# A change to a kernel

A Trainium2 kernel in raw Bass. Each change is traced through the code before it is run; then its result is given, and at the end why.

## The inputs

From the reference program:

~~~python
kernel_name = 'mk_seq_preln_d1_jaxref_r8_e4fd31'
_drawn_inputs = setup_inputs
def setup_inputs(seed: int=0):
    np.random.seed(seed)
    _w = jnp.asarray
    def _L0_attn_setup():
        import jax, jax.numpy as jnp
        import numpy as np
        HIDDEN = 256
        NUM_HEADS = 16
        HEAD_DIM = 128
        WINDOW = 128
        ROPE_THETA = 10000.0
        B, L = (1, 512)
        def _apply_rotary(x, cos, sin):
            d2 = x.shape[-1] // 2
            x1, x2 = (x[..., :d2], x[..., d2:])
            return jnp.concatenate([x1 * cos - x2 * sin, x2 * cos + x1 * sin], axis=-1)
        key = jax.random.key(seed)
        k0, k1, k2, k3, k4 = jax.random.split(key, 5)
        s = 1.0 / np.sqrt(HIDDEN)
        return {'hidden_states': jax.random.normal(k0, (B, L, HIDDEN), dtype=jnp.float32), 'wq': jax.random.normal(k1, (HIDDEN, NUM_HEADS * HEAD_DIM), dtype=jnp.float32) * s, 'wk': jax.random.normal(k2, (HIDDEN, NUM_HEADS * HEAD_DIM), dtype=jnp.float32) * s, 'wv': jax.random.normal(k3, (HIDDEN, NUM_HEADS * HEAD_DIM), dtype=jnp.float32) * s, 'wo': jax.random.normal(k4, (NUM_HEADS * HEAD_DIM, HIDDEN), dtype=jnp.float32) * s}
    _L0_attn_in = _L0_attn_setup()
    def _L0_ffn_setup():
        import jax, jax.numpy as jnp
        import numpy as np
        EPS = 1e-08
        def _bit_quant(w):
            scale = jnp.maximum(jnp.mean(jnp.abs(w)), EPS)
            w_ternary = jnp.clip(jnp.round(w / scale), -1.0, 1.0)
            return w + jax.lax.stop_gradient(w_ternary - w)
        key = jax.random.key(seed)
        k = jax.random.split(key, 5)
        emb, dff = (256, 1024)
        B, S = (4, 256)
        x = jax.random.normal(k[0], (B, S, emb), dtype=jnp.float32)
        w1 = jax.random.normal(k[1], (dff, emb), dtype=jnp.float32) * 0.02
        b1 = jax.random.normal(k[2], (dff,), dtype=jnp.float32) * 0.02
        w2 = jax.random.normal(k[3], (emb, dff), dtype=jnp.float32) * 0.02
        b2 = jax.random.normal(k[4], (emb,), dtype=jnp.float32) * 0.02
        return {'x': x, 'w1': w1, 'b1': b1, 'w2': w2, 'b2': b2}
    _L0_ffn_in = _L0_ffn_setup()
    _d = {'L0_attn_hidden_states': _L0_attn_in['hidden_states'], 'L0_attn_wq': _L0_attn_in['wq'], 'L0_attn_wk': _L0_attn_in['wk'], 'L0_attn_wv': _L0_attn_in['wv'], 'L0_attn_wo': _L0_attn_in['wo'], 'L0_ffn_w1': _L0_ffn_in['w1'], 'L0_ffn_b1': _L0_ffn_in['b1'], 'L0_ffn_w2': _L0_ffn_in['w2'], 'L0_ffn_b2': _L0_ffn_in['b2']}
    _x0 = _d['L0_attn_hidden_states']
    _d['L0_attn_hidden_states'] = jax.random.normal(jax.random.fold_in(jax.random.key(seed), 1), (1, 1024, 256), dtype=_x0.dtype)
    del _x0
    return _d
def setup_inputs(seed=0):
    import zlib
    import numpy as np
    out = dict(_drawn_inputs(seed))
    spreads = {}
    factors = {'L0_ffn_b1': 42.62, 'L0_ffn_b2': 64.0}
    for name, (base, spread) in spreads.items():
        noise = np.random.default_rng([zlib.crc32(name.encode()), seed]).standard_normal(out[name].shape)
        drawn = base * np.exp(spread * noise) if base else spread * noise
        out[name] = jnp.asarray(drawn.astype(out[name].dtype))
    for name, factor in factors.items():
        out[name] = (out[name] * factor).astype(out[name].dtype)
    return out
~~~

## The kernel

This version passes the check below.

~~~python
from contextlib import ExitStack
import concourse.bass as bass
from concourse import mybir
P = 128
ALU = mybir.AluOpType
ACT = mybir.ActivationFunctionType
AX = mybir.AxisListType
F32 = mybir.dt.float32
F32R = mybir.dt.float32r
BIG = 3.4028234663852886e38
def preln_block_kernel(nc, x, wq, wk, wv, wo, w1t, b1, w2t, b2, cos_t, sin_t, in_prev, mask_t, ident, out):
    T, D = x.shape
    HD = P
    HEADS = wq.shape[1] // HD
    PAIRS = HEADS // 2
    NT = T // P
    KD = D // P
    F = w1t.shape[1]
    NF = F // P
    HALF = T // 2
    SCALE = float(HD) ** -0.5
    EPS_LN = 1e-5
    EPS_Q = 1e-8
    NW = D * F
    CHUNKS = 4 * HEADS
    STEPS = 4 * HEADS
    assert T == 1024 and D == 256 and F == 1024
    with ExitStack() as ctx:
        def sb(name, shape, dt=F32):
            return ctx.enter_context(nc.sbuf_tensor(name, shape, dt))
        def bank(name):
            return ctx.enter_context(nc.psum_tensor(name, [P, 512], F32))
        def sem(name):
            return ctx.enter_context(nc.semaphore(name))
        xres = sb("xres", [P, NT, D])
        xnorm = sb("xnorm", [P, NT, D])
        xT_hi = sb("xT_hi", [P, KD, T], F32R)
        xT_lo = sb("xT_lo", [P, KD, T], F32R)
        qk_raw = [sb(f"qk_raw{a}", [P, 2, KD, HD]) for a in range(2)]
        qk_hi = [sb(f"qk_hi{a}", [P, 2, KD, HD], F32R) for a in range(2)]
        qk_lo = [sb(f"qk_lo{a}", [P, 2, KD, HD], F32R) for a in range(2)]
        v_raw = sb("v_raw", [P, KD, 2 * HD])
        v_hi = sb("v_hi", [P, KD, 2 * HD], F32R)
        v_lo = sb("v_lo", [P, KD, 2 * HD], F32R)
        o_raw = sb("o_raw", [P, 2, D])
        o_hi = [sb(f"o_hi{i}", [P, 2, D], F32R) for i in range(2)]
        o_lo = [sb(f"o_lo{i}", [P, 2, D], F32R) for i in range(2)]
        turn = [sb(f"turn{i}", [P, 512]) for i in range(4)]
        by_sin = [sb(f"by_sin{i}", [P, 512]) for i in range(2)]
        swapped = [sb(f"swapped{i}", [P, 512]) for i in range(2)]
        cos_sb = sb("cos_sb", [P, T])
        sin_sb = sb("sin_sb", [P, T])
        in_prev_sb = sb("in_prev_sb", [P, P], mybir.dt.int32)
        mask_sb = sb("mask_sb", [P, 2, P])
        nothing = sb("nothing", [P, P])
        no_prev = sb("no_prev", [P, P])
        ident_sb = sb("ident_sb", [P, P])
        probs = [sb(f"probs{i}", [P, 2, P]) for i in range(2)]
        negmax = sb("negmax", [P, 2, 2])
        rowsum = sb("rowsum", [P, 2, 2])
        rinv = sb("rinv", [P, 2, 2])
        probsT = sb("probsT", [P, 2, 2, P])
        v_sb = sb("v_sb", [P, NT, 2 * HD])
        gT_hi = sb("gT_hi", [P, NF, T], F32R)
        gT_lo = sb("gT_lo", [P, NF, T], F32R)
        def rot_hi(head, w):
            return gT_hi[:, 2 * (head % 2) + w]
        def rot_lo(head, w):
            return gT_lo[:, 2 * (head % 2) + w]
        def oT_hi(head):
            return gT_hi[:, 4 + head % 4]
        def oT_lo(head):
            return gT_lo[:, 4 + head % 4]
        w1_raw = sb("w1_raw", [P, KD * F])
        w2_raw = sb("w2_raw", [P, NF * D])
        w1_sb = sb("w1_sb", [P, KD, F], F32R)
        w2_sb = sb("w2_sb", [P, NF, D], F32R)
        b1_sb = sb("b1_sb", [P, NF])
        b2_sb = sb("b2_sb", [P, D])
        stats = sb("stats", [P, NT, 6])
        mv = sb("mv", [P, NT, 2])
        rstd = sb("rstd", [P, NT])
        var_eps = sb("var_eps", [P, NT])
        minus_half = sb("minus_half", [P, NT])
        mean_ones = sb("mean_ones", [P, P])
        abs_sum = sb("abs_sum", [P, 2, 4])
        mean_abs = sb("mean_abs", [P, 2])
        thr = sb("thr", [P, 2, 2])
        final = xnorm
        PR = [bank(f"PR{i}") for i in range(2)]
        SC = [bank(f"SC{i}") for i in range(2)]
        PT = bank("PT")
        OT = bank("OT")
        VO = [bank(f"VO{i}") for i in range(2)]
        x_in = [sem(f"x_in{i}") for i in range(4)]
        sin_in = [sem(f"sin_in{i}") for i in range(2)]
        cos_in = [sem(f"cos_in{i}") for i in range(2)]
        mask_in = sem("mask_in")
        ident_in = sem("ident_in")
        bias_in = sem("bias_in")
        w12_in = sem("w12_in")
        qk_in = [sem(f"qk_in{a}") for a in range(2)]
        v_in = sem("v_in")
        o_in = sem("o_in")
        swap_in = [sem(f"swap_in{i}") for i in range(2)]
        consts_set = sem("consts_set")
        nothing_set = sem("nothing_set")
        no_prev_set = sem("no_prev_set")
        bn_done = sem("bn_done")
        aggr_done = sem("aggr_done")
        var_ready = sem("var_ready")
        rstd_ready = sem("rstd_ready")
        xn_ready = sem("xn_ready")
        xt_ready = sem("xt_ready")
        xt_hi_done = sem("xt_hi_done")
        xt_lo_done = sem("xt_lo_done")
        qkhi_done = sem("qkhi_done")
        qklo_done = sem("qklo_done")
        vhi_done = sem("vhi_done")
        vlo_done = sem("vlo_done")
        ohi_done = sem("ohi_done")
        olo_done = sem("olo_done")
        proj_done = sem("proj_done")
        cos_done = sem("cos_done")
        sin_done = sem("sin_done")
        rot_done = sem("rot_done")
        rothi_done = sem("rothi_done")
        rotlo_done = sem("rotlo_done")
        scores_done = sem("scores_done")
        merged = sem("merged")
        negmax_done = sem("negmax_done")
        exp_done = sem("exp_done")
        rinv_done = sem("rinv_done")
        scaled = sem("scaled")
        pt_done = sem("pt_done")
        pt_masked = sem("pt_masked")
        pv_done = sem("pv_done")
        othi_done = sem("othi_done")
        otlo_done = sem("otlo_done")
        v_done = sem("v_done")
        v_copied = sem("v_copied")
        wo_done = sem("wo_done")
        wo_added = sem("wo_added")
        abs_done = sem("abs_done")
        mean_done = sem("mean_done")
        mean_read = sem("mean_read")
        thr_done = sem("thr_done")
        below_done = sem("below_done")
        tern_done = sem("tern_done")
        h_done = sem("h_done")
        gelu_done = sem("gelu_done")
        ghi_done = [sem("ghi_dve"), sem("ghi_act")]
        glo_done = sem("glo_done")
        b2_added = sem("b2_added")
        y_done = sem("y_done")
        fin_done = sem("fin_done")
        out_done = sem("out_done")
        LP = STEPS - 8
        def step(n):
            if n < LP:
                return n // 4, n % 4
            s = n - LP
            return 2 * PAIRS - 2 + s // 2 % 2, 2 * (s // 4) + s % 2
        def chunk(m):
            if m < LP:
                return m // 4, m % 4
            s = m - LP
            return 2 * PAIRS - 2 + s // 2 % 2, 2 * (s // 4) + s % 2
        step_of = {step(n): n for n in range(STEPS)}
        chunk_of = {chunk(m): m for m in range(CHUNKS)}
        def fills(n):
            if n >= LP:
                e = 4 * PAIRS
                return ((("v", e - 3),), (("v", e - 2),), (("v", e - 1),), (("o", e - 8),), (("o", e - 7),),
                        (("o", e - 4), ("o", e - 3)), (("o", e - 6),), (("o", e - 5),))[n - LP]
            if n < 2:
                return (("v", n + 2),)
            p, s = n // 8, n % 8
            if s == 7:
                return (("v", 4 * p + 4),)
            if s < 3:
                return (("v", 4 * p + s + 1),) if p > 0 else ()
            return (("o", 4 * p + s - 7),) if p > 0 else ()
        in_banks = [("v", 0), ("v", 1)] + [f for n in range(STEPS) for f in fills(n)]
        in_banks += [("o", 4 * PAIRS - 2), ("o", 4 * PAIRS - 1)]
        o_at = {i: at for at, i in enumerate(i for kind, i in in_banks if kind == "o")}
        def before_in_bank(kind, i):
            at = in_banks.index((kind, i))
            earlier = [f for f in in_banks[:at] if f[1] % 2 == i % 2]
            return earlier[-1] if earlier else None
        def ot_bank(n):
            return VO[n % 2] if 2 <= n <= 5 else OT
        def half_of(c):
            return slice((c // 2) * HALF, (c // 2 + 1) * HALF)
        MEANS_AT = 20
        BELOW_AT = 25
        PIECES = 8
        def piece(k, i):
            w = (w1_raw, w2_raw)[k][:] if i is None else (w1_raw, w2_raw)[k][:, i * 512:(i + 1) * 512]
            d = (w1_sb, w2_sb)[k][:].rearrange("p a b -> p (a b)")[:, i * 512:(i + 1) * 512]
            return w, d
        hb = [PR[0], PR[1], SC[0], SC[1]]
        yb = [VO[0], VO[1], SC[0], SC[1], VO[0], VO[1], PT, OT]
        xt_banks = {(0, 0): SC, (0, 1): SC, (1, 0): PR, (1, 1): [PT, OT]}
        block = ctx.enter_context(nc.Block())
        @block.sync
        def _(sp):
            xv = x.rearrange("(t p) d -> p t d", p=P)
            ov = out.rearrange("(t p) d -> p t d", p=P)
            def load_head(head):
                a = head % 2
                for w, src in ((0, wq), (1, wk)):
                    s = src.rearrange("(k p) n -> p k n", p=P)
                    sp.dma_start(qk_raw[a][:, w], s[:, :, head * HD:(head + 1) * HD]).then_inc(qk_in[a], 16)
            def load_v(pair):
                s = wv.rearrange("(k p) n -> p k n", p=P)
                sp.dma_start(v_raw[:], s[:, :, pair * 2 * HD:(pair + 1) * 2 * HD]).then_inc(v_in, 16)
            def load_o(pair):
                s = wo[pair * 2 * HD:(pair + 1) * 2 * HD, :].rearrange("(a p) n -> p a n", p=P)
                sp.dma_start(o_raw[:], s).then_inc(o_in, 16)
            def load_table(half, table):
                hs = slice(half * HALF, (half + 1) * HALF)
                if table is cos_sb:
                    sp.dma_start(cos_sb[:, hs], cos_t[:, hs]).then_inc(cos_in[half], 16)
                else:
                    for to, fr in ((0, HD // 2), (HD // 2, 0)):
                        sp.dma_start(sin_sb[to:to + HD // 2, hs], sin_t[fr:fr + HD // 2, hs]).then_inc(sin_in[half], 16)
            def load_w12(i):
                if i < 4:
                    fs = slice(i * F // 4, (i + 1) * F // 4)
                    sp.dma_start(w1_raw[:].rearrange("p (k f) -> p k f", k=KD)[:, :, fs],
                                 w1t.rearrange("(k p) f -> p k f", p=P)[:, :, fs]).then_inc(w12_in, 16)
                else:
                    fs = slice((i - 4) * NF // 4, (i - 3) * NF // 4)
                    sp.dma_start(w2_raw[:].rearrange("p (f n) -> p f n", f=NF)[:, fs],
                                 w2t.rearrange("(f p) n -> p f n", p=P)[:, fs]).then_inc(w12_in, 16)
            def swap(m):
                sp.wait_ge(sin_done, m + 1)
                for to, fr in ((0, HD // 2), (HD // 2, 0)):
                    sp.dma_start(swapped[m % 2][to:to + HD // 2, :],
                                 by_sin[m % 2][fr:fr + HD // 2, :]).then_inc(swap_in[m % 2], 16)
            for i in range(2):
                sp.dma_start(xres[:, 2 * i:2 * i + 2], xv[:, 2 * i:2 * i + 2]).then_inc(x_in[i], 16)
            load_head(0)
            sp.dma_start(ident_sb[:], ident).then_inc(ident_in, 16)
            for i in range(2, 4):
                sp.dma_start(xres[:, 2 * i:2 * i + 2], xv[:, 2 * i:2 * i + 2]).then_inc(x_in[i], 16)
            load_table(0, sin_sb)
            load_v(0)
            load_table(0, cos_sb)
            load_table(1, sin_sb)
            load_head(1)
            load_table(1, cos_sb)
            sp.dma_start(in_prev_sb[:], in_prev).then_inc(mask_in, 16)
            sp.dma_start(mask_sb[:].rearrange("p b q -> p (b q)"), mask_t).then_inc(mask_in, 16)
            swap(0)
            swap(1)
            sp.wait_ge(qklo_done, 1)
            load_head(2)
            swap(2)
            swap(3)
            sp.wait_ge(vlo_done, 1)
            load_v(1)
            sp.wait_ge(qklo_done, 2)
            load_head(3)
            load_o(0)
            for n in range(STEPS - 4):
                p, s = n // 8, n % 8
                swap(n + 4)
                if 1 <= n <= 8:
                    load_w12(n - 1)
                if n == 10:
                    sp.dma_start(b1_sb[:], b1).then_inc(bias_in, 16)
                    sp.dma_start(b2_sb[:], b2.rearrange("(a d) -> a d", a=1).broadcast_to([P, D])).then_inc(bias_in, 16)
                if s == 3 and p < PAIRS - 2:
                    sp.wait_ge(qklo_done, 2 * p + 3)
                    load_head(2 * p + 4)
                if s == 7 and p < PAIRS - 2:
                    sp.wait_ge(qklo_done, 2 * p + 4)
                    load_head(2 * p + 5)
                if s == 5 and p < PAIRS - 2:
                    sp.wait_ge(vlo_done, p + 2)
                    load_v(p + 2)
                if s == 1 and p > 0:
                    sp.wait_ge(olo_done, p)
                    load_o(p)
            pieces = [(0, 2), (2, 4), (4, 6), (6, 7), (7, 8)]
            for t0, t1 in pieces:
                sp.wait_ge(fin_done, t1)
                sp.dma_start(ov[:, t0:t1], final[:, t0:t1]).then_inc(out_done, 16)
            sp.wait_ge(out_done, 16 * len(pieces))
        @block.tensor
        def _(pe):
            mm = nc.tensor.matmul
            def transpose_x(ln, half):
                banks = xt_banks[ln, half]
                if ln == 0 and half == 1:
                    pe.wait_ge(xt_lo_done, 2)
                if ln == 1 and half == 0:
                    pe.wait_ge(cos_done, CHUNKS)
                if ln == 1 and half == 1:
                    pe.wait_ge(pt_masked, STEPS)
                    pe.wait_ge(otlo_done, STEPS)
                for t in range(4):
                    pe.wait_ge(xn_ready, ln * NT + half * 4 + t + 1)
                    for kd in range(KD):
                        tr = nc.tensor.transpose(banks[kd][:, t * P:(t + 1) * P],
                                                 xnorm[:, half * 4 + t, kd * P:(kd + 1) * P], ident_sb[:])
                        if t == 3:
                            tr.then_inc(xt_ready, 1)
            def keep_warm(bank, products):
                for _ in range(products):
                    mm(bank[:, 0:P], mean_ones[:], mean_ones[:], start=True, stop=True)
            def bank_free(kind, i):
                user = before_in_bank(kind, i)
                if user is not None:
                    pe.wait_ge(*((v_copied, user[1] + 1) if user[0] == "v" else (wo_added, o_at[user[1]] + 1)))
            def project(m, split=None):
                head, c = chunk(m)
                a = head % 2
                if c == 0:
                    pe.wait_ge(qklo_done, head + 1)
                if m >= 2:
                    pe.wait_ge(cos_done, m - 1)
                n = 0
                for kd in range(KD):
                    if split is not None:
                        pe.wait_ge(xt_lo_done, split + kd + 1)
                    for wt, xt in ((qk_lo[a], xT_hi), (qk_hi[a], xT_lo), (qk_hi[a], xT_hi)):
                        last = mm(PR[m % 2][:], wt[:, c % 2, kd], xt[:, kd, half_of(c)],
                                  start=(n == 0), stop=(n == 3 * KD - 1))
                        n += 1
                last.then_inc(proj_done, 1)
            def project_v(v):
                p, c = v // 4, v % 4
                if c == 0:
                    pe.wait_ge(vlo_done, p + 1)
                if v in (4, 5):
                    pe.wait_ge(otlo_done, v + 1)
                bank_free("v", v)
                for i in range(2):
                    t = 2 * c + i
                    n = 0
                    for kd in range(KD):
                        for xt, wt in ((xT_hi, v_lo), (xT_lo, v_hi), (xT_hi, v_hi)):
                            last = mm(VO[v % 2][:, i * 256:(i + 1) * 256], xt[:, kd, t * P:(t + 1) * P], wt[:, kd],
                                      start=(n == 0), stop=(n == 3 * KD - 1))
                            n += 1
                last.then_inc(v_done, 1)
            def project_out(w):
                p, c = w // 4, w % 4
                if c == 0:
                    pe.wait_ge(olo_done, p + 1)
                pe.wait_ge(otlo_done, max(step_of[2 * p, c], step_of[2 * p + 1, c]) + 1)
                bank_free("o", w)
                for i in range(2):
                    t = 2 * c + i
                    n = 0
                    for a in range(2):
                        head = 2 * p + a
                        for ot, wt in ((oT_hi(head), o_lo[p % 2]), (oT_lo(head), o_hi[p % 2]), (oT_hi(head), o_hi[p % 2])):
                            last = mm(VO[w % 2][:, i * 256:(i + 1) * 256], ot[:, t * P:(t + 1) * P], wt[:, a],
                                      start=(n == 0), stop=(n == 5))
                            n += 1
                last.then_inc(wo_done, 1)
            def scores(n):
                head, j = step(n)
                if j % 2 == 0:
                    pe.wait_ge(rotlo_done, chunk_of[head, j + 1] + 1)
                if n >= 2:
                    pe.wait_ge(exp_done, 2 * n - 2)
                for i in range(2):
                    t = 2 * j + i
                    k0 = max(t - 1, 0)
                    o0 = i * 256 + (k0 - t + 1) * P
                    terms = ((rot_lo(head, 0), rot_hi(head, 1)), (rot_hi(head, 0), rot_lo(head, 1)),
                             (rot_hi(head, 0), rot_hi(head, 1)))
                    for p_, (q, k) in enumerate(terms):
                        last = mm(SC[n % 2][:, o0:(i + 1) * 256], q[:, t * P:(t + 1) * P], k[:, k0 * P:(t + 1) * P],
                                  start=(p_ == 0), stop=(p_ == 2))
                last.then_inc(scores_done, 1)
            def transpose_probs(n):
                pe.wait_ge(scaled, n + 1)
                if n > 0:
                    pe.wait_ge(pt_masked, n)
                if n == MEANS_AT:
                    pe.wait_ge(mean_read, 2)
                for i in range(2):
                    last = nc.tensor.transpose(PT[:, i * P:(i + 1) * P], probs[n % 2][:, i], ident_sb[:])
                last.then_inc(pt_done, 1)
            def weigh_v(n):
                head, j = step(n)
                a = head % 2
                pe.wait_ge(pt_masked, n + 1)
                pe.wait_ge(v_copied, 4 * (head // 2) + j + 1)
                if n in (2, 3):
                    bank_free("v", n + 2)
                elif n > 0:
                    pe.wait_ge(otlo_done, {4: 3, 5: 4, 6: 2}.get(n, n))
                for i in range(2):
                    t = 2 * j + i
                    b0 = 1 if t == 0 else 0
                    for b in range(b0, 2):
                        last = mm(ot_bank(n)[:, i * P:(i + 1) * P], v_sb[:, t - 1 + b, a * HD:(a + 1) * HD],
                                  probsT[:, i, b], start=(b == b0), stop=(b == 1))
                last.then_inc(pv_done, 1)
            def means_of_abs():
                pe.wait_ge(abs_done, 8)
                pe.wait_ge(pt_masked, MEANS_AT - 1)
                mm(PT[:, 256:264], mean_ones[:], abs_sum[:].rearrange("p k i -> p (k i)"),
                   start=True, stop=True).then_inc(mean_done, 1)
            def fill(n):
                for kind, i in fills(n):
                    (project_v if kind == "v" else project_out)(i)
            def ffn1(k):
                half, f = k // NF, k % NF
                if k == 0:
                    pe.wait_ge(tern_done, 4)
                if k in (2, 3):
                    pe.wait_ge(exp_done, 2 * STEPS)
                if k >= 4:
                    pe.wait_ge(glo_done, k - 3)
                if k in (10, 11):
                    pe.wait_ge(fin_done, k - 7)
                for kd in range(KD):
                    if f == 0:
                        pe.wait_ge(xt_lo_done, (2 + half) * KD + kd + 1)
                    for p_, xt in enumerate((xT_lo, xT_hi)):
                        last = mm(hb[k % 4][:], w1_sb[:, kd, f * P:(f + 1) * P],
                                  xt[:, kd, half * HALF:(half + 1) * HALF],
                                  start=(kd == 0 and p_ == 0), stop=(kd == KD - 1 and p_ == 1))
                last.then_inc(h_done, 1)
            def ffn2(g):
                tiles = (2 * g, 2 * g + 1)
                if g == 0:
                    pe.wait_ge(tern_done, 8)
                    pe.wait_ge(wo_added, 4 * PAIRS)
                if g == 2:
                    pe.wait_ge(fin_done, 2)
                if g == 3:
                    pe.wait_ge(xt_lo_done, 4 * KD)
                for f in range(NF):
                    if g % 2 == 0 or f == NF - 1:
                        pe.wait_ge(glo_done, (g // 2) * NF + f + 1)
                    for t in tiles:
                        for p_, gt in enumerate((gT_lo, gT_hi)):
                            last = mm(yb[t][:, 0:256], gt[:, f, t * P:(t + 1) * P], w2_sb[:, f],
                                      start=(f == 0 and p_ == 0), stop=(f == NF - 1 and p_ == 1))
                        if f == NF - 1:
                            last.then_inc(y_done, 1)
            pe.wait_ge(consts_set, 1)
            keep_warm(VO[0], 13)
            pe.wait_ge(ident_in, 16)
            transpose_x(0, 0)
            keep_warm(VO[0], 7)
            project(0, 0)
            project(1)
            project_v(0)
            project_v(1)
            transpose_x(0, 1)
            project(2, KD)
            for n in range(STEPS):
                scores(n)
                if n == 0:
                    project(3)
                    fill(0)
                if n == MEANS_AT:
                    means_of_abs()
                if n > 0:
                    transpose_probs(n - 1)
                if n + 4 < CHUNKS:
                    project(n + 4)
                if n == STEPS - 1:
                    transpose_x(1, 0)
                if n > 0:
                    fill(n)
                    weigh_v(n - 1)
            ffn1(0)
            ffn1(1)
            transpose_probs(STEPS - 1)
            ffn1(2)
            weigh_v(STEPS - 1)
            ffn1(3)
            project_out(4 * PAIRS - 2)
            ffn1(4)
            project_out(4 * PAIRS - 1)
            for k in range(5, NF):
                ffn1(k)
            ffn2(0)
            transpose_x(1, 1)
            ffn2(1)
            for k in range(NF, 2 * NF):
                ffn1(k)
            ffn2(2)
            ffn2(3)
        @block.scalar
        def _(act):
            copy = nc.scalar.copy
            def xt_hi(ln, half):
                banks = xt_banks[ln, half]
                for kd in range(KD):
                    act.wait_ge(xt_ready, ln * 4 + half * 2 + kd + 1)
                    copy(xT_hi[:, kd, half * HALF:(half + 1) * HALF], banks[kd][:]).then_inc(xt_hi_done, 1)
            def qkhi(head):
                a = head % 2
                act.wait_ge(qk_in[a], 32 * (head // 2 + 1))
                if head >= 2:
                    act.wait_ge(proj_done, 4 * (head - 1))
                copy(qk_hi[a][:], qk_raw[a][:]).then_inc(qkhi_done, 1)
            def vhi(pair):
                act.wait_ge(v_in, 16 * (pair + 1))
                if pair > 0:
                    act.wait_ge(v_done, 4 * pair)
                copy(v_hi[:], v_raw[:]).then_inc(vhi_done, 1)
            def ohi(pair):
                act.wait_ge(o_in, 16 * (pair + 1))
                if pair > 1:
                    act.wait_ge(wo_done, 4 * (pair - 1))
                copy(o_hi[pair % 2][:], o_raw[:]).then_inc(ohi_done, 1)
            def rothi(m):
                head, c = chunk(m)
                act.wait_ge(rot_done, m + 1)
                copy(rot_hi(head, c % 2)[:, half_of(c)], turn[m % 4][:]).then_inc(rothi_done, 1)
            def exps(n):
                act.wait_ge(negmax_done, n + 1)
                for i in range(2):
                    nc.scalar.activation(probs[n % 2][:, i], SC[n % 2][:, i * 256 + P:(i + 1) * 256], ACT.Exp,
                                         bias=negmax[:, n % 2, i:i + 1],
                                         accum_out=rowsum[:, n % 2, i:i + 1]).then_inc(exp_done, 1)
            def scale_probs(n):
                act.wait_ge(rinv_done, n + 1)
                for i in range(2):
                    last = nc.scalar.activation(probs[n % 2][:, i], probs[n % 2][:, i], ACT.Copy,
                                                scale=rinv[:, n % 2, i:i + 1])
                last.then_inc(scaled, 1)
            def copy_v(v):
                c = v % 4
                act.wait_ge(v_done, v + 1)
                copy(v_sb[:, 2 * c:2 * c + 2], VO[v % 2][:].rearrange("p (t n) -> p t n", t=2)).then_inc(v_copied, 1)
            def ot_hi(n):
                head, j = step(n)
                act.wait_ge(pv_done, n + 1)
                copy(oT_hi(head)[:, 2 * j * P:(2 * j + 2) * P], ot_bank(n)[:, 0:256]).then_inc(othi_done, 1)
            def abs_sums(i):
                act.wait_ge(w12_in, 16 * 8)
                raw, dest = piece(i // 4, i % 4)
                nc.scalar.activation(dest, raw, ACT.Abs,
                                     accum_out=abs_sum[:, i // 4, i % 4:i % 4 + 1]).then_inc(abs_done, 1)
            def gelu(k):
                act.wait_ge(h_done, k + 1)
                nc.scalar.activation(hb[k % 4][:], hb[k % 4][:], ACT.Gelu,
                                     bias=b1_sb[:, k % NF:k % NF + 1]).then_inc(gelu_done, 1)
            def ghi(k):
                hs = slice((k // NF) * HALF, (k // NF + 1) * HALF)
                act.wait_ge(gelu_done, k + 1)
                copy(gT_hi[:, k % NF, hs], hb[k % 4][:]).then_inc(ghi_done[1], 1)
            nc.scalar.preload_act_table(ACT.Exp)
            qkhi(0)
            xt_hi(0, 0)
            vhi(0)
            qkhi(1)
            copy_v(0)
            xt_hi(0, 1)
            rothi(0)
            rothi(1)
            copy_v(1)
            for n in range(STEPS):
                p, s = n // 8, n % 8
                if n >= 2:
                    ot_hi(n - 2)
                if n == STEPS - 1:
                    xt_hi(1, 0)
                exps(n)
                if n == STEPS - 1:
                    ot_hi(n - 1)
                    nc.scalar.preload_act_table(ACT.Gelu)
                if n > 0:
                    for kind, i in fills(n - 1):
                        if kind == "v":
                            copy_v(i)
                scale_probs(n)
                if n == 0:
                    rothi(2)
                if n + 3 < CHUNKS:
                    rothi(n + 3)
                if s == 1 and p < PAIRS - 1:
                    qkhi(2 * p + 2)
                if s == 3 and p < PAIRS - 1:
                    vhi(p + 1)
                if s == (4 if p == PAIRS - 2 else 5) and p < PAIRS - 1:
                    qkhi(2 * p + 3)
                if s == 7 and p < PAIRS - 1:
                    ohi(p)
                if s == 2 and p == PAIRS - 1:
                    ohi(p)
                if 10 <= n < 18:
                    abs_sums(n - 10)
            act.wait_ge(bias_in, 32)
            for k in range(2 * NF):
                gelu(k)
                if k == 1:
                    ot_hi(STEPS - 1)
                if k % 2 == 1:
                    ghi(k)
                if k == NF - 1:
                    xt_hi(1, 1)
        @block.vector
        def _(dve):
            tt = nc.vector.tensor_tensor
            def tile_stats(ln, t):
                if ln == 0:
                    dve.wait_ge(x_in[t // 2], 16)
                else:
                    dve.wait_ge(wo_added, max(o_at[4 * PAIRS - 8 + t // 2], o_at[4 * PAIRS - 4 + t // 2]) + 1)
                nc.vector.bn_stats(stats[:, t], xres[:, t]).then_inc(bn_done, 1)
            def moments(ln, half):
                hs = slice(half * 4, half * 4 + 4)
                for t in range(half * 4, half * 4 + 4):
                    dve.wait_ge(bn_done, ln * NT + t + 1)
                    nc.vector.bn_aggr(mv[:, t], stats[:, t]).then_inc(aggr_done, 1)
                dve.wait_ge(aggr_done, ln * NT + half * 4 + 4)
                nc.vector.tensor_scalar(var_eps[:, hs], mv[:, hs, 1], EPS_LN, None, ALU.add).then_inc(var_ready, 1)
            def normalise(ln, half):
                dve.wait_ge(rstd_ready, 2 * ln + half + 1)
                for t in range(half * 4, half * 4 + 4):
                    nc.vector.tensor_scalar(xnorm[:, t], xres[:, t], mv[:, t, 0:1], rstd[:, t:t + 1],
                                            ALU.subtract, ALU.mult).then_inc(xn_ready, 1)
            def xt_lo(ln, half):
                banks = xt_banks[ln, half]
                hs = slice(half * HALF, (half + 1) * HALF)
                for kd in range(KD):
                    dve.wait_ge(xt_hi_done, ln * 4 + half * 2 + kd + 1)
                    tt(xT_lo[:, kd, hs], banks[kd][:], xT_hi[:, kd, hs].bitcast(F32),
                       ALU.subtract).then_inc(xt_lo_done, 1)
            def times_table(dest, m, table):
                c = chunk(m)[1]
                if c % 2 == 0:
                    return nc.vector.scalar_tensor_tensor(dest[:], PR[m % 2][:], SCALE, table[:, half_of(c)],
                                                          ALU.mult, ALU.mult)
                return tt(dest[:], PR[m % 2][:], table[:, half_of(c)], ALU.mult)
            def times_sin(m):
                dve.wait_ge(proj_done, m + 1)
                if m >= 2:
                    dve.wait_ge(rot_done, m - 1)
                times_table(by_sin[m % 2], m, sin_sb).then_inc(sin_done, 1)
            def times_cos(m):
                if m >= 4:
                    dve.wait_ge(rotlo_done, m - 3)
                times_table(turn[m % 4], m, cos_sb).then_inc(cos_done, 1)
            def rotate(m):
                dve.wait_ge(swap_in[m % 2], 32 * (m // 2 + 1))
                dve.wait_ge(cos_done, m + 1)
                tt(turn[m % 4][:], turn[m % 4][:], swapped[m % 2][:], ALU.add).then_inc(rot_done, 1)
            def rotlo(m):
                head, c = chunk(m)
                dve.wait_ge(rothi_done, m + 1)
                tt(rot_lo(head, c % 2)[:, half_of(c)], turn[m % 4][:], rot_hi(head, c % 2)[:, half_of(c)].bitcast(F32),
                   ALU.subtract).then_inc(rotlo_done, 1)
            def merge(n):
                j = step(n)[1]
                dve.wait_ge(scores_done, n + 1)
                sc = SC[n % 2][:].rearrange("p (i b k) -> p i b k", i=2, b=2)
                if j == 0:
                    tt(sc[:, 0, 1], sc[:, 0, 1], no_prev[:], ALU.add)
                    nc.vector.copy_predicated(sc[:, 1, 1], in_prev_sb[:], sc[:, 1, 0]).then_inc(merged, 1)
                else:
                    nc.vector.copy_predicated(sc[:, :, 1], in_prev_sb[:].unsqueeze(1).broadcast_to([P, 2, P]),
                                              sc[:, :, 0]).then_inc(merged, 1)
                dve.wait_ge(merged, n + 1)
                nc.vector.tensor_reduce(negmax[:, n % 2], sc[:, :, 1], AX.X, ALU.max,
                                        negate=True).then_inc(negmax_done, 1)
            def inverse_sum(n):
                dve.wait_ge(exp_done, 2 * n + 2)
                nc.vector.reciprocal(rinv[:, n % 2], rowsum[:, n % 2]).then_inc(rinv_done, 1)
            def mask_pt(n):
                dve.wait_ge(pt_done, n + 1)
                if n > 0:
                    dve.wait_ge(pv_done, n)
                tt(probsT[:], PT[:, 0:256].rearrange("p (i q) -> p i q", i=2).unsqueeze(2).broadcast_to([P, 2, 2, P]),
                   mask_sb[:].unsqueeze(1).broadcast_to([P, 2, 2, P]), ALU.mult).then_inc(pt_masked, 1)
            def ot_lo(n):
                head, j = step(n)
                dve.wait_ge(othi_done, n + 1)
                ts = slice(2 * j * P, (2 * j + 2) * P)
                tt(oT_lo(head)[:, ts], ot_bank(n)[:, 0:256], oT_hi(head)[:, ts].bitcast(F32), ALU.subtract).then_inc(otlo_done, 1)
            def add_out(w):
                c = w % 4
                dve.wait_ge(wo_done, o_at[w] + 1)
                ts = slice(2 * c, 2 * c + 2)
                tt(xres[:, ts], VO[w % 2][:].rearrange("p (t d) -> p t d", t=2), xres[:, ts], ALU.add).then_inc(wo_added, 1)
            def mean_sums():
                dve.wait_ge(mean_done, 1)
                for k in range(2):
                    nc.vector.tensor_reduce(mean_abs[:, k:k + 1], PT[:, 256 + 4 * k:260 + 4 * k], AX.X,
                                            ALU.add).then_inc(mean_read, 1)
            def thresholds():
                dve.wait_ge(mean_read, 2)
                nc.vector.tensor_scalar(thr[:, :, 0], mean_abs[:], EPS_Q, 0.5, ALU.max, ALU.mult)
                nc.vector.tensor_scalar(thr[:, :, 1], mean_abs[:], EPS_Q, -0.5, ALU.max, ALU.mult).then_inc(thr_done, 1)
            def ternary(i):
                raw, dest = piece(i // 4, i % 4)
                dve.wait_ge(below_done, i + 1)
                if i == 0:
                    dve.wait_ge(thr_done, 1)
                nc.vector.scalar_tensor_tensor(dest, raw, thr[:, i // 4, 0:1], dest.bitcast(F32), ALU.is_gt,
                                               ALU.subtract).then_inc(tern_done, 1)
            def ghi(k):
                hs = slice((k // NF) * HALF, (k // NF + 1) * HALF)
                dve.wait_ge(gelu_done, k + 1)
                nc.vector.tensor_copy(gT_hi[:, k % NF, hs], hb[k % 4][:]).then_inc(ghi_done[0], 1)
            def glo(k):
                hs = slice((k // NF) * HALF, (k // NF + 1) * HALF)
                dve.wait_ge(ghi_done[k % 2], k // 2 + 1)
                tt(gT_lo[:, k % NF, hs], hb[k % 4][:], gT_hi[:, k % NF, hs].bitcast(F32),
                   ALU.subtract).then_inc(glo_done, 1)
            def finish(t):
                dve.wait_ge(b2_added, t + 1)
                dve.wait_ge(y_done, t + 1)
                tt(final[:, t], yb[t][:, 0:256], xres[:, t], ALU.add).then_inc(fin_done, 1)
            nc.vector.memset(mean_ones[:], 1.0 / NW)
            nc.vector.memset(minus_half[:], -0.5).then_inc(consts_set, 1)
            for t in range(4):
                tile_stats(0, t)
            moments(0, 0)
            normalise(0, 0)
            tile_stats(0, 4)
            tile_stats(0, 5)
            xt_lo(0, 0)
            tile_stats(0, 6)
            tile_stats(0, 7)
            moments(0, 1)
            dve.wait_ge(sin_in[0], 32)
            times_sin(0)
            dve.wait_ge(cos_in[0], 16)
            times_cos(0)
            times_sin(1)
            times_cos(1)
            normalise(0, 1)
            rotate(0)
            rotate(1)
            xt_lo(0, 1)
            rotlo(0)
            rotlo(1)
            dve.wait_ge(nothing_set, 1)
            dve.wait_ge(mask_in, 32)
            nc.vector.copy_predicated(no_prev[:], in_prev_sb[:], nothing[:]).then_inc(no_prev_set, 1)
            dve.wait_ge(sin_in[1], 32)
            times_sin(2)
            dve.wait_ge(cos_in[1], 16)
            times_cos(2)
            dve.wait_ge(no_prev_set, 1)
            for n in range(STEPS):
                if n == STEPS - 2:
                    add_out(4 * PAIRS - 3)
                    tile_stats(1, 2)
                    tile_stats(1, 3)
                    moments(1, 0)
                if n == STEPS - 1:
                    ot_lo(n - 2)
                merge(n)
                if n > 0:
                    mask_pt(n - 1)
                if n == MEANS_AT:
                    mean_sums()
                if 1 < n < STEPS - 1:
                    ot_lo(n - 2)
                if n == 0:
                    times_sin(3)
                    times_cos(3)
                if n == STEPS - 2:
                    normalise(1, 0)
                if n + 4 < CHUNKS:
                    times_sin(n + 4)
                inverse_sum(n)
                if n + 4 < CHUNKS:
                    times_cos(n + 4)
                if n <= LP + 4:
                    for kind, w in fills(n - 1):
                        if kind == "o" and n > 0:
                            add_out(w)
                if n == LP + 4:
                    add_out(4 * PAIRS - 7)
                if n == STEPS - 3:
                    add_out(4 * PAIRS - 4)
                    tile_stats(1, 0)
                    tile_stats(1, 1)
                if n == STEPS - 2:
                    add_out(4 * PAIRS - 6)
                if n == MEANS_AT:
                    thresholds()
                i = (n - BELOW_AT - 1) // 2
                if n > BELOW_AT and (n - BELOW_AT) % 2 == 1 and i < PIECES:
                    ternary(i)
            xt_lo(1, 0)
            add_out(4 * PAIRS - 5)
            ot_lo(STEPS - 2)
            mask_pt(STEPS - 1)
            ghi(0)
            glo(0)
            ot_lo(STEPS - 1)
            glo(1)
            add_out(4 * PAIRS - 2)
            ghi(2)
            glo(2)
            glo(3)
            tile_stats(1, 4)
            tile_stats(1, 5)
            add_out(4 * PAIRS - 1)
            tile_stats(1, 6)
            tile_stats(1, 7)
            moments(1, 1)
            ghi(4)
            glo(4)
            normalise(1, 1)
            glo(5)
            ghi(6)
            glo(6)
            glo(7)
            xt_lo(1, 1)
            for t in range(4):
                finish(t)
            for k in range(NF, 2 * NF, 2):
                ghi(k)
                glo(k)
                glo(k + 1)
            for t in range(4, NT):
                finish(t)
        @block.gpsimd
        def _(pool):
            tt = nc.gpsimd.tensor_tensor
            def rsqrt(ln, half):
                hs = slice(half * 4, half * 4 + 4)
                pool.wait_ge(var_ready, 2 * ln + half + 1)
                tt(rstd[:, hs], var_eps[:, hs], minus_half[:, hs], ALU.pow).then_inc(rstd_ready, 1)
            def qklo(head):
                a = head % 2
                pool.wait_ge(qkhi_done, head + 1)
                tt(qk_lo[a][:], qk_raw[a][:], qk_hi[a][:].bitcast(F32), ALU.subtract).then_inc(qklo_done, 1)
            def vlo(pair):
                pool.wait_ge(vhi_done, pair + 1)
                tt(v_lo[:], v_raw[:], v_hi[:].bitcast(F32), ALU.subtract).then_inc(vlo_done, 1)
            def olo(pair):
                pool.wait_ge(ohi_done, pair + 1)
                tt(o_lo[pair % 2][:], o_raw[:], o_hi[pair % 2][:].bitcast(F32), ALU.subtract).then_inc(olo_done, 1)
            def rotate(m):
                pool.wait_ge(swap_in[m % 2], 32 * (m // 2 + 1))
                pool.wait_ge(cos_done, m + 1)
                tt(turn[m % 4][:], turn[m % 4][:], swapped[m % 2][:], ALU.add).then_inc(rot_done, 1)
            def rotlo(m):
                head, c = chunk(m)
                pool.wait_ge(rothi_done, m + 1)
                tt(rot_lo(head, c % 2)[:, half_of(c)], turn[m % 4][:], rot_hi(head, c % 2)[:, half_of(c)].bitcast(F32),
                   ALU.subtract).then_inc(rotlo_done, 1)
            def below(i):
                raw, dest = piece(i // 4, i % 4)
                if i == 0:
                    pool.wait_ge(thr_done, 1)
                nc.gpsimd.tensor_scalar(dest, raw, thr[:, i // 4, 1:2], None, ALU.is_lt).then_inc(below_done, 1)
            nc.gpsimd.memset(nothing[:], -BIG)
            nc.gpsimd.memset(no_prev[:], 0.0).then_inc(nothing_set, 1)
            pool.wait_ge(consts_set, 1)
            rsqrt(0, 0)
            pool.wait_ge(xn_ready, 4)
            qklo(0)
            vlo(0)
            rsqrt(0, 1)
            pool.wait_ge(rot_done, 2)
            qklo(1)
            rotate(2)
            pool.wait_ge(rotlo_done, 2)
            for n in range(STEPS - 2):
                p, s = n // 8, n % 8
                rotlo(n + 2)
                if n + 3 < CHUNKS:
                    rotate(n + 3)
                if s == 2 and p < PAIRS - 1:
                    qklo(2 * p + 2)
                if s == 4 and p < PAIRS - 1:
                    vlo(p + 1)
                if s == (5 if p == PAIRS - 2 else 6) and p < PAIRS - 1:
                    qklo(2 * p + 3)
                if s == 0 and p > 0:
                    olo(p - 1)
                if s == 3 and p == PAIRS - 1:
                    olo(p)
                if n >= BELOW_AT and (n - BELOW_AT) % 2 == 0 and (n - BELOW_AT) // 2 < PIECES:
                    below((n - BELOW_AT) // 2)
            rsqrt(1, 0)
            pool.wait_ge(bias_in, 32)
            for half in range(2):
                if half == 1:
                    rsqrt(1, 1)
                pool.wait_ge(xn_ready, NT + 4 * half + 4)
                for t in range(4 * half, 4 * half + 4):
                    tt(xres[:, t], xres[:, t], b2_sb[:], ALU.add).then_inc(b2_added, 1)
def tables(T, HD):
    import numpy as np
    inv_freq = (np.float32(1.0) / np.power(np.float32(10000.0), np.arange(0, HD, 2, dtype=np.float32) / np.float32(HD))).astype(np.float32)
    freqs = np.arange(T, dtype=np.float32)[:, None] * inv_freq[None, :]
    c, s = np.cos(freqs).astype(np.float32).T, np.sin(freqs).astype(np.float32).T
    q = np.arange(HD)[:, None]
    k = np.arange(HD)[None, :]
    prev = k > q
    mask_t = np.concatenate([prev.T, ~prev.T], 1)
    return {"cos_t": np.concatenate([c, c], 0), "sin_t": np.concatenate([-s, s], 0),
            "in_prev": prev.astype(np.int32), "mask_t": mask_t.astype(np.float32), "ident": np.eye(HD, dtype=np.float32)}
def kernel(L0_attn_hidden_states, L0_attn_wq, L0_attn_wk, L0_attn_wv, L0_attn_wo, L0_ffn_w1, L0_ffn_b1, L0_ffn_w2,
           L0_ffn_b2):
    import numpy as np
    import concourse.bacc as bacc
    from concourse.bass_utils import run_bass_kernel_spmd as run
    x = np.asarray(L0_attn_hidden_states)
    arrays = {"x": x[0], "wq": L0_attn_wq, "wk": L0_attn_wk, "wv": L0_attn_wv, "wo": L0_attn_wo,
              "w1t": np.asarray(L0_ffn_w1).T, "b1": np.asarray(L0_ffn_b1).reshape(-1, P).T, "w2t": np.asarray(L0_ffn_w2).T, "b2": L0_ffn_b2,
              **tables(x.shape[1], P)}
    arrays = {k: np.ascontiguousarray(v) for k, v in arrays.items()}
    nc = bacc.Bacc("TRN2", target_bir_lowering=False, num_devices=1)
    args = {k: nc.dram_tensor(f"in_{k}", v.shape, mybir.dt.from_np(v.dtype), kind="ExternalInput").ap()
            for k, v in arrays.items()}
    out = nc.dram_tensor("out_y", x[0].shape, F32, kind="ExternalOutput").ap()
    preln_block_kernel(nc, out=out, **args)
    r = run(nc, [{f"in_{k}": v for k, v in arrays.items()}], core_ids=[0])
    return r.results[0]["out_y"].reshape(x.shape)
~~~

## The check

Each version is built for the chip and then run in the instruction-level simulator with its race detector on. The run must end, and the outputs must be finite and agree with the reference within bounds. A version can fail by a data race, a semaphore race, a deadlock, NaN or inf, wrong values, a read of memory that it has not written, or a refusal by the build. The simulator fills memory that was never written with NaN and refuses most reads of bytes that still belong to an earlier tile.

## Change 1, to the kernel above

~~~diff
--- before.py
+++ after.py
@@ -831,7 +831,7 @@
             def rsqrt(ln, half):
                 hs = slice(half * 4, half * 4 + 4)
                 pool.wait_ge(var_ready, 2 * ln + half + 1)
-                tt(rstd[:, hs], var_eps[:, hs], minus_half[:, hs], ALU.pow).then_inc(rstd_ready, 1)
+                nc.gpsimd.tensor_scalar(rstd[:, hs], mv[:, hs, 1], EPS_LN, -0.5, ALU.add, ALU.pow).then_inc(rstd_ready, 1)
             def qklo(head):
                 a = head % 2
                 pool.wait_ge(qkhi_done, head + 1)
~~~

### Trace

1. The single hunk, in Pool's `rsqrt(ln, half)`: the `tensor_tensor` pow over `var_eps[:, hs]` and `minus_half[:, hs]` becomes a `tensor_scalar` reading `mv[:, hs, 1]`, with immediates `EPS_LN` and `-0.5`, ops `ALU.add` then `ALU.pow`. It still writes `rstd[:, hs]`, still increments `rstd_ready` by 1, and still waits on `var_ready` at `2 * ln + half + 1`. Nothing is removed on DVE: `var_eps` is still computed and `minus_half` still memset.

2. Shapes. `mv` is [P, 8, 2], so `mv[:, hs, 1]` is [P, 4] with element step 2. `rstd[:, hs]` is [P, 4] with step 1. Counts agree at 4. DVE's own `tensor_scalar(var_eps[:, hs], mv[:, hs, 1], ...)` takes the same input view, so the view itself builds. Both operands are SBUF, which GpSimd may access.

3. Is the instruction legal on GpSimd? `below` already issues `nc.gpsimd.tensor_scalar(dest, raw, thr[...], None, ALU.is_lt)`, so the opcode exists there. The two-op form with two immediates is used on DVE in `thresholds`: `mean_abs[:], EPS_Q, 0.5, ALU.max, ALU.mult`. `ALU.pow` on Pool is already used by the old line through `tensor_tensor`. Pow as the second op of a `tensor_scalar` on Pool is not otherwise printed, and the Trainium skill does not say it is refused. The mix of add and pow is arithmetic in both stages, with no bitwise op mixed in. Some residual risk stays here.

4. Who writes `mv`, and is Pool ordered after that? `moments` issues four `bn_aggr(mv[:, t], stats[:, t])`, each `.then_inc(aggr_done, 1)`. Then `dve.wait_ge(aggr_done, ln * NT + half * 4 + 4)`, then the `var_eps` op with `.then_inc(var_ready, 1)`. For (0,0) the wait is 4, for (0,1) it is 8, for (1,0) 12, for (1,1) 16. These equal the full number of aggregations issued so far, so all have completed. The increment of `var_ready` fires on completion of an instruction that started after that wait. Pool waits `var_ready` at 1, 2, 3, 4, so the order from `bn_aggr` to Pool's read runs transitively through DVE. The race detector should follow that chain, since the wait on DVE precedes the incrementing instruction.

5. Does a later write to `mv` hit Pool's new read? `mv[:, 0:4]` is written next in `moments(1, 0)`. Pool's read for (0,0) increments `rstd_ready` to 1, and DVE's `normalise(0, 0)` waits `rstd_ready >= 1` before going on. For half 1, `normalise(0, 1)` waits for 2, well ahead of the loop at n = STEPS - 2. `moments(1, 1)` writes `mv[:, 4:8]`, read by `rsqrt(0, 1)`, likewise closed. So write-after-read on `mv` is ordered on the same DVE queue behind a wait.

6. `rstd` overwrite: `rsqrt(1, 0)` writes `rstd[:, 0:4]` that `normalise(0, 0)` read. DVE's later `var_ready` count 3 lies far behind `xn_ready` waits: PE transposes wait `xn_ready` and DVE's `xt_lo` waits on their consequences. The write range and wait are unaltered, as is `normalise(1, 1)`'s dependence on 4. The chain is closed through `xt_hi_done`.

7. Does the removed read take an ordering with it? `pool.wait_ge(consts_set, 1)` still stands, now merely unneeded. `var_eps` now has a writer and no reader; a rewrite for `ln` 1 by DVE of [0:4] follows its earlier completion, which was proven by `rstd_ready` from a Pool instruction behind `var_ready`. That path is intact.

8. Values: is (var + 1e-5) ** -0.5 still what is computed? Stage 0 is add 1e-5, stage 1 raises to -0.5 with the stream as base and the scalar as exponent, matching the old operand order of `var_eps` pow `minus_half`. No reverse flag is given. The variance is nonnegative, so the base is at least 1e-5 and the result is finite. The fp32 intermediate was stored as fp32 before, so rounding is essentially equal. `1e-5` and `-0.5` sit as fp32 immediates.

9. Positional arguments: `(out, in, scalar1, scalar2, op0, op1)` matches `normalise`'s call with `ALU.subtract, ALU.mult`. Neighbours on Pool: after the `ln` 0 calls, next are `wait_ge(xn_ready, 4)` or `qklo`, and after the `ln` 1 calls the adds of `b2_sb` into `xres`; none touches `mv` or `rstd`. Semaphore counts and the deadlock picture are unchanged.

10. Weighing: no fault was found. The riskiest access is Pool's direct read of `mv`, closed by `dve.wait_ge(aggr_done, ...)` before the op that increments `var_ready`, and by `normalise`'s wait on `rstd_ready` against rewrites. The remaining doubt is a build refusal of pow in Pool's `tensor_scalar`. The forecast is a pass.

Verdict before the run: it passes the check (chance of passing: 88 in 100).

### Result

The version was refused by the build.

~~~text
AssertionError: tensor_scalar on nc.gpsimd: op0=add and op1=pow must each be one of bypass, add, subtract, mult, max, min, is_equal, is_gt, is_ge, is_le, is_lt, the Pool engine's TENSOR_SCALAR op set (neuron-cc: NCC_IXCG966 "Instruction engine check failed (Pool)"; a bit-vector op pair is a Vector-engine-only form there, NCC_IBIR766). not_equal and the bit-vector ops run on nc.vector.tensor_scalar; divide, pow, mod and abs_max on neither engine's tensor_scalar
  line 921, in kernel: preln_block_kernel(nc, out=out, **args)
  line 828, in preln_block_kernel: @block.gpsimd
  line 862, in _: rsqrt(0, 0)
  line 834, in rsqrt: nc.gpsimd.tensor_scalar(rstd[:, hs], mv[:, hs, 1], EPS_LN, -0.5, ALU.add, ALU.pow).then_inc(rstd_ready, 1)
~~~

## Trying a fix

The build refuses `rsqrt(0, 0)` because `pow` is outside the op set of Pool's `tensor_scalar`. The message lists `add` as allowed and says that neither engine's `tensor_scalar` takes `pow`. Change 1 set this off by fusing `ALU.add, ALU.pow` into that form; step 3 left it as residual risk. The old `tensor_tensor` pow built. A repair has to keep Pool's direct read of `mv` and its own epsilon add, but raise to the power through `tt` with `minus_half`. The sum can stand in `rstd[:, hs]`, since DVE still writes `var_eps`. The second Pool instruction reads what the first wrote, so a completion semaphore and a wait must stand between them. No other printed `tensor_scalar` uses `pow`.

~~~diff
--- before.py
+++ after.py
@@ -110,4 +110,5 @@
         aggr_done = sem("aggr_done")
         var_ready = sem("var_ready")
+        eps_added = sem("eps_added")
         rstd_ready = sem("rstd_ready")
         xn_ready = sem("xn_ready")
@@ -832,5 +833,7 @@
                 hs = slice(half * 4, half * 4 + 4)
                 pool.wait_ge(var_ready, 2 * ln + half + 1)
-                nc.gpsimd.tensor_scalar(rstd[:, hs], mv[:, hs, 1], EPS_LN, -0.5, ALU.add, ALU.pow).then_inc(rstd_ready, 1)
+                nc.gpsimd.tensor_scalar(rstd[:, hs], mv[:, hs, 1], EPS_LN, None, ALU.add).then_inc(eps_added, 1)
+                pool.wait_ge(eps_added, 2 * ln + half + 1)
+                tt(rstd[:, hs], rstd[:, hs], minus_half[:, hs], ALU.pow).then_inc(rstd_ready, 1)
             def qklo(head):
                 a = head % 2
~~~

Both ops now have accepted Pool forms. `eps_added` reaches 1 to 4 in call order, matching each wait, and only the pow increments `rstd_ready`. Pool's waits for `xn_ready` at 4 and `NT + 4` cover the old reads of both halves of `rstd`, and `consts_set` covers `minus_half`. The new risks are one more semaphore, an immediate scalar on Pool and an in-place pow; all look small, so a pass is expected. Chance of passing: 94 in 100.

The patched version passed the check.

The run confirms that both Pool forms build and that the values and ordering hold in the simulator; the patched version was not run on a chip. The patch cures the fault and keeps Pool's direct read of `mv`. It gives up the single fused instruction and its immediate exponent for two instructions with a wait between them. DVE's add into `var_eps` still runs with no reader, though its increment of `var_ready` is still needed; waiting on `aggr_done` in Pool could replace both.

## Why change 1 failed

The deciding rule comes from the message: on Pool, both ops of a `tensor_scalar` must belong to that instruction's own set, and the power op is outside it. The refusal falls on `op1=pow`, since `add` is in the set, whatever the operands hold and whoever wrote them.

Before the change, `rsqrt` raised to the power with a `tensor_tensor`, taking the exponent from the memset tile `minus_half`, and DVE's `tensor_scalar` did the add beforehand, so no `tensor_scalar` carried the power.

On a chip. The build refuses this version, so no program exists and nothing reaches a chip.

The trace in hindsight. Step 3 went wrong in its weighing. It asked whether the instruction is legal on GpSimd and let three pieces stand for a whole: `below` with `ALU.is_lt`, `thresholds` with `ALU.max, ALU.mult` on the other engine, and the old `pow` in a `tensor_tensor`. None is `pow` in a `tensor_scalar`; the assumption was that an op accepted by one instruction on an engine is accepted by another. The step named the gap, and step 10 named a build refusal as the remaining doubt, yet the odds were set at 88.

The printed code gave a hint: `var_eps` and the constant tile `minus_half` exist to feed `ALU.pow` as tensors, which is a roundabout way if an immediate exponent were allowed. The message gives the exact op set.

Step 8's account of the values describes an instruction that was never built. The wait counts in step 4 (1 to 4, and 4, 8, 12, 16) recount correctly but do not decide the case; the patched version relies on them for its read of `mv`. The wait on `consts_set`, which step 7 calls unneeded under the change, covers a read again there, because the power reads `minus_half`.

To carry over. When a change puts an ALU op into a `tensor_scalar` on Pool, check each op against the list the message gives for that instruction: `pow` is not in it, though `tensor_tensor` there builds with it. Moving the instruction to the Vector engine does not help, since the message says that `pow` runs on neither engine's `tensor_scalar`.
